# A change to a kernel

A Trainium2 kernel in raw Bass. Each change is traced through the code before it is run; then its result is given, and at the end why.

## The inputs

The reference program's inputs, by name, type and shape:

~~~text
x: float32 [12500, 64]
src: int32 [212500]
dst: int32 [212500]
edge_attr_16: float32 [212500, 16]
L0_gnn_enc_W: float32 [64, 64]
L0_gnn_enc_b: float32 [64]
L0_gnn_msg_W1: float32 [3, 144, 64]
L0_gnn_msg_b1: float32 [3, 64]
L0_gnn_msg_W2: float32 [3, 64, 64]
L0_gnn_msg_b2: float32 [3, 64]
L0_gnn_gru_Wih: float32 [3, 64, 192]
L0_gnn_gru_Whh: float32 [3, 64, 192]
L0_gnn_gru_bih: float32 [3, 192]
L0_gnn_gru_bhh: float32 [3, 192]
L0_gnn_ro_W1: float32 [64, 64]
L0_gnn_ro_b1: float32 [64]
L0_gnn_ro_W2: float32 [64, 64]
L0_gnn_ro_b2: float32 [64]
~~~

## The kernel

This version passes the check below. Parts that the changes do not touch are left out, as marked.

~~~python
import concourse.bass as bass
from concourse import mybir
from contextlib import ExitStack
F32 = mybir.dt.float32
BF16 = mybir.dt.bfloat16
I32 = mybir.dt.int32
U32 = mybir.dt.uint32
U8 = mybir.dt.uint8
ALU = mybir.AluOpType
ACT = mybir.ActivationFunctionType
AX = mybir.AxisListType
LAYERS = 3
HID = 64
EDGE_DIM = 16
NODES = 12500
EDGES = 212500
EDGE_TILES = 8
STEP = EDGE_TILES * 128
STEPS = -(-EDGES // STEP)
WINDOW = 96
KEDGE = WINDOW + 1 + EDGE_DIM
GROUP = 4
GROUPS = STEPS // GROUP
BLOCKS = 2
RUN = EDGE_TILES // BLOCKS
PAIR = 2 * HID
HOT = WINDOW + 2
# ... lines 28 to 32 left out
LOOPS = STEPS // LOOP_STEPS
CHUNK = 468
CPART = CHUNK // 4
CHUNKS = -(-NODES // CHUNK)
LOOPED = CHUNKS - 1
HALF = LOOP_STEPS // 2
NPAD = CHUNKS * CHUNK
NWIN = NPAD + WINDOW
# ... lines 41 to 43 left out
NLAST = (CHUNKS - 1) * CHUNK + LAST_PARTS * 4
END_PARTS = 96
END = NLAST - 2 * END_PARTS
SPANS = [(c * CHUNK, CHUNK // 4, 4) for c in range(CHUNKS - 1)] + [((CHUNKS - 1) * CHUNK, (END - (CHUNKS - 1) * CHUNK) // 4, 4), (END, END_PARTS, 2)]
FAST_CHUNKS = len(SPANS)
# ... lines 49 to 51 left out
GATHER_SLOTS = LOOP_STEPS
# ... lines 53 to 58 left out
ROW_SLOTS = 7
# ... lines 60 to 63 left out
AHEAD_OF = 5
PIECE = (128 - SP_ROWS) // PIECES
SINGLE_SEMS = 4
SINGLES = GROUPS - 1
# ... lines 68 to 74 stand in the diff
GRU_OPS = 6
NORM_OPS = 9
EPS = 1e-5
def build(nc, io):
    with ExitStack() as ctx:
        def sb(name, shape, dt=F32):
            return ctx.enter_context(nc.sbuf_tensor(name, shape, dt))
        def sem(name):
            return ctx.enter_context(nc.semaphore(name))
        p_tab = [nc.dram_tensor(f"p_tab{l}", [NPAD, HID], F32).ap() for l in range(LAYERS)]
        q_tab = [nc.dram_tensor(f"q_tab{l}", [NWIN, HID], F32).ap() for l in range(LAYERS)]
# ... lines 86 to 100 left out
        enc_w1 = sb("enc_w1", [128, 2, 2 * HID])
# ... lines 102 to 104 left out
        w2t_b2 = sb("w2t_b2", [HID, LAYERS, 2 * HID + HID + 1])
        wih = sb("wih", [HID, LAYERS, 3 * HID])
        gate_w = sb("gate_w", [128, LAYERS, 4 * HID])
        sum_w = sb("sum_w", [128, LAYERS, 4 * HID])
        count_w = sb("count_w", [HID + 1, LAYERS, 3 * HID])
# ... lines 110 to 121 left out
        dst_i = sb("dst_i", [128, STEPS, EDGE_TILES], I32)
# ... lines 123 to 136 left out
        flags = sb("flags", [1, 2], I32)
# ... lines 138 to 141 left out
        sums = sb("sums", [128, NWIN + 4])
        x_halves = sums[:, 0:ENC_PAIRS * CHUNK]
        idx_all = sb("idx_all", [128, STEPS, EDGE_TILES], U32)
# ... lines 145 to 151 stand in the diff
        pick = [sb(f"pick{s}", [128, STEP]) for s in range(2)]
        hot_rows = [pick[s][:, 0:GROUP * 128] for s in range(2)]
        windows_sb = sb("windows_sb", [128, GROUP, BLOCKS * PAIR])
        spare = [pick[s][:, GROUP * 128:STEP] for s in range(2)]
        windows_of = [windows_sb[:, s, :] for s in range(GROUP)] + [
            spare[s // 2][:, s % 2 * BLOCKS * PAIR:(s % 2 + 1) * BLOCKS * PAIR] for s in range(GROUP)]
        hot_t_all = windows_sb[:].rearrange("p s f -> p (s f)").bitcast(BF16)
        hot_t = [hot_t_all[:, s * EDGE_TILES * WINDOW:(s + 1) * EDGE_TILES * WINDOW].rearrange("p (g n) -> p g n", n=WINDOW) for s in range(2)]
        source = sb("source", [128, LAYERS, 2, HID])
        zr = sb("zr", [128, CHUNK])
# ... lines 162 to 164 left out
        raw_nodes = zr[0:GROUPS, 0:128].bitcast(I32)
        offsets = p_src[ROW_SLOTS].rearrange("p t f -> p (t f)")[0:GROUPS, 0:128].bitcast(I32)
        first_i = both[0:STEPS // 2, 0:2 * BLOCKS * 128].bitcast(I32)
# ... lines 168 to 171 left out
        folds = sb("folds", [128, BLOCKS, PAIR])
        counts_all = sb("counts", [128, 2 * CHUNK], BF16)
        counts = [counts_all[:, s * GROUP * BLOCKS * 34:(s + 1) * GROUP * BLOCKS * 34].rearrange("p (b c) -> p b c", c=34) for s in range(2)]
        chunk = counts_all[:].bitcast(F32)[:, 0:CHUNK]
        chunk_sum = sb("chunk_sum", [128, CHUNK])
        n_hi = sb("n_hi", [128, CHUNK])
        zdiff = sb("zdiff", [128, CHUNK])
        h_next = sb("h_next", [128, CHUNK])
        spots = zdiff[0:STEPS // 2, 0:2 * STEPS].rearrange("p (k s) -> p k s", k=2)
# ... lines 181 to 188 stand in the diff
        yc = sb("yc", [CPART, 4, HID])
        ysq = sb("ysq", [CPART, 4, HID])
        ysum = sb("ysum", [CPART, 4])
        ymean = sb("ymean", [CPART, 4])
        vsum = sb("vsum", [CPART, 4])
        veps = sb("veps", [CPART, 4])
        sd = sb("sd", [CPART, 4])
        rstd = sb("rstd", [CPART, 4])
        y_out = sb("y_out", [CPART, 4, HID])
        bank = [ctx.enter_context(nc.psum_tensor(f"bank{i}", [128, 512], F32)) for i in range(5)]
        iota_ps = bank[0][:, 0:WINDOW]
        sum_ps = bank[1]
        zr_ps, n_ps, pq_ps = bank[2], bank[3], bank[4]
        work_ps = ctx.enter_context(nc.psum_tensor("work_ps", [128, 3 * EDGE_TILES * HID], F32))
# ... lines 203 to 214 left out
        dst_in = sem("dst_in")
        steps_in = sem("steps_in")
        weights_in = sem("weights_in")
# ... lines 218 to 220 left out
        setup = sem("setup")
        vw_ps = sem("vw_ps")
        vw_sb = sem("vw_sb")
# ... lines 224 to 226 left out
        sums_clear = sem("sums_clear")
# ... lines 228 to 232 left out
        idx_all_in = sem("idx_all_in")
        first_in = sem("first_in")
# ... lines 235 to 255 left out
        enc_in = sem("enc_in")
        x_in = [sem(f"x_in{q}") for q in range(len(X_PIECES))]
        w1_ps = sem("w1_ps")
# ... lines 259 to 265 stand in the diff
        gathered = [sem(f"gathered{s}") for s in range(GATHER_SLOTS)]
        nodes_raw = sem("nodes_raw")
        offsets_made = sem("offsets_made")
# ... lines 269 to 307 left out
            return (k - s) * (each // slots) + each
        def cols(c):
            return bass.ds(c * CHUNK, CHUNK)
# ... lines 311 to 321 stand in the diff
        def settle(eng):
            eng.sem_inc(pace, 1)
        def load_flags(eng):
            eng.wait_ge(windows, 1)
            return (eng.value_load(flags[0:1, 0:1], min_val=1, max_val=MAX_PASSES),
                    eng.value_load(flags[0:1, 1:2], min_val=0, max_val=STEPS + MAX_PASSES))
        def run_slow(eng, l, passes, lead=None, front=None, back=None, trail=None, chunk_begin=None,
                     chunk_stage=None, end_pass=None, end_passes=None):
            k0 = 0 if l == 0 else passes * (l * STEPS)
            last = k0 + passes * STEPS - 1
# ... lines 332 to 366 left out
        def gathers_of(m):
            return LAST_TILES if m == STEPS - 1 else EDGE_TILES - has_singles(m)
        def has_singles(m):
            return m % GROUP == GROUP - 1 and m // GROUP < SINGLES
        def single_rows(eng, kind, l, m, first, n, landed):
            k = l * STEPS + m
            table = p_tab[l].bitcast(U8).rearrange("n b -> (n b)")
# ... lines 374 to 407 left out
        def span_rows(table, c):
            at, p, each = SPANS[c]
            return table[at:at + p * each].rearrange("(p j) f -> p j f", j=each)
        def nodes_of(c):
            return slice(SPANS[c][0], SPANS[c][0] + wide(c))
        def results_of(c):
            return (bank[0] if c == LOOPS else n_ps)[0:SPANS[c][1], 0:SPANS[c][2] * HID]
        def group_bases(eng, kind, g):
            return nc.values_load_multi_w_load_instructions(
                base_i[0:1, GROUP * g:GROUP * (g + 1)], engines=(kind,), min_val=0, max_val=NODES,
                skip_runtime_bounds_check_because="base_i is a destination, at most NODES")[1]
        def parts(c):
            return LAST_PARTS if isinstance(c, int) and c == CHUNKS - 1 else CPART
# ... lines 421 to 427 stand in the diff
        @block.sync
        def _(sp):
            sp.dma_start(enc_wt[HID:128], io["enc_wt"]).then_inc(enc_in, 16)
            sp.dma_start(w1_nodes[HID:128], io["w1_nodes"]).then_inc(enc_in, 16)
# ... lines 432 to 448 stand in the diff
                             first_rel.rearrange("r (s b p) -> r s b p", s=2, b=BLOCKS)[:, :, b]).then_inc(rel_stored, 16)
            sp.wait_ge(zeroed, 1)
            sp.dma_start(q_tab[0][NPAD:NWIN, :], zeros[0:WINDOW, 0:HID]).then_inc(zero_rows, 16)
            for l in range(1, LAYERS):
                sp.dma_start(q_tab[l][NLAST:NWIN, :].rearrange("(p j) f -> p j f", j=2),
                             zeros[0:(NWIN - NLAST) // 2, 0:2 * HID].rearrange("p (j f) -> p j f", j=2)).then_inc(zero_rows, 16)
            passes, slow = load_flags(sp)
            def lead(l, m, k, g, s):
                if s % HALF == 0:
# ... lines 458 to 460 left out
                    sp.dma_start(idx[h][:], io["src"][:, bass.ds(m, HALF), :]).then_inc(idx_in[h], 16)
            def front(l, m, k, g, s):
# ... lines 463 to 467 left out
                sp.dma_start(pick[s][WINDOW + 1:KEDGE, :].rearrange("f (t p) -> f t p", p=128),
                             io["edge_s"][bass.ds(m, 1)].rearrange("o (t f) p -> f (o t) p", f=EDGE_DIM)).then_inc(edge_in[s], 16)
                base = sp.value_load(base_i[0:1, bass.ds(m, 1)], min_val=0, max_val=NODES)
                sp.dma_start(source[0:WINDOW, l, s, :], q_tab[l][bass.ds(base, WINDOW), :]).then_inc(edge_in[s], 16)
# ... lines 472 to 480 left out
            def chunk_stage(l, j, c, last):
                if l == LAYERS - 1 and j == 2:
                    sp.wait_ge(norm, c * NORM_OPS + 1)
                    settle(sp)
                    sp.dma_start(x_rows[0:parts(c)], chunk_rows(io["x_pad"], c, parts(c))).then_inc(xr_in, 16)
# ... lines 486 to 502 left out
            def shift_counts(c):
                sp.wait_ge(kept, last_of(0, c) + 1)
                first = max(SPANS[c][0], 1)
# ... lines 506 to 550 left out
        def _(pool):
# ... lines 552 to 563 left out
            pool.dma_start(enc_w[HID:128, :], io["enc_W"]).then_inc(weights_in, 16)
            pool.dma_start(enc_b[HID:128, :], io["enc_b"]).then_inc(weights_in, 16)
            pool.dma_start(w2t_b2[:], io["w2t_b2"]).then_inc(weights_in, 16)
            pool.dma_start(wih[:], io["wih"]).then_inc(weights_in, 16)
            pool.dma_start(bias_zr[:], io["bih"][0:128, :]).then_inc(weights_in, 16)
            pool.dma_start(bias_hzr[:], io["bhh"][0:128, :]).then_inc(weights_in, 16)
            pool.dma_start(bias_in[:], io["bih"][128:192, :]).then_inc(weights_in, 16)
            pool.dma_start(bias_hn[HID:128, :], io["bhh"][128:192, :]).then_inc(weights_in, 16)
            pool.dma_start(ro_w1[HID:128, :], io["ro_W1"]).then_inc(weights_in, 16)
            pool.dma_start(ro_b1[:], io["ro_b1"]).then_inc(weights_in, 16)
            pool.dma_start(ro_w2b[:], io["ro_w2b"]).then_inc(weights_in, 16)
            for s in range(2):
                pool.dma_start(source[WINDOW:KEDGE, :, s, :], io["w1_edge"]).then_inc(weights_in, 16)
            pool.dma_start(w1_edges[:], io["w1_edges"]).then_inc(weights_in, 16)
            pool.wait_ge(setup, 1)
            pool.dma_start(gate_w[HID:128, :, 0:2 * HID], io["whh"][:, :, 0:2 * HID]).then_inc(weights_in, 16)
            pool.dma_start(gate_w[HID:128, :, 3 * HID:4 * HID], io["whh"][:, :, 2 * HID:3 * HID]).then_inc(weights_in, 16)
            pool.wait_ge(consts, 2)
            ones = (pick[0][WINDOW:128, :], msg[0][:], pick[1][WINDOW:128, :], msg[1][:], hid[HID:HID + 1, :])
            for n, rows in enumerate(ones):
                if n:
# ... lines 585 to 590 stand in the diff
                if s % HALF == 0:
                    pool.wait_ge(idx_in[h], arrivals(k, s, 16, LOOP_STEPS))
                pool.wait_ge(added, slot_free(k, GATHER_SLOTS))
                settle(pool)
                short = isinstance(m, int) and m == STEPS - 1
                for t in range(LAST_TILES if short else EDGE_TILES):
                    rows = LAST_ROWS if short and t == LAST_TILES - 1 else 128
                    pool.indirect_dma_start(
                        out=p_src[s][0:rows, t, :], out_offset=None, in_=p_tab[l][0:NODES, :],
                        in_offset=bass.IndirectOffsetOnAxis(ap=idx[h][0:rows, s % HALF, t:t + 1], axis=0)).then_inc(gathered[s], 16)
            def end_pass(l, w, k):
                pool.wait_ge(added, done(k))
                settle(pool)
                each = 16 * EDGE_TILES * STEPS // GATHER_SLOTS
                pool.inc_swdge_sem(gathered, [each] * (GATHER_SLOTS - 1) + [each - SHORT], mode="sub")
                pool.sem_inc(pass_read, 1)
            with pool.If(slow == 0):
# ... lines 608 to 614 stand in the diff
                        for t in range(gathers_of(m)):
                            rows = LAST_ROWS if m == STEPS - 1 and t == LAST_TILES - 1 else 128
                            pool.indirect_dma_start(
# ... lines 618 to 623 stand in the diff
        @block.tensor
        def _(pe):
            pe.wait_ge(enc_in, 32)
# ... lines 627 to 658 stand in the diff
            for t in range(2):
                last = nc.tensor.matmul(n_ps[0:WINDOW + 1, 0:HID], enc_b_last[HID:128, :], w1_nodes[HID:128, 0, t * HID:(t + 1) * HID],
                                        start=(t == 0), stop=(t == 1))
            last.then_inc(enc_bias_ps, 1)
            pe.wait_ge(enc_bias, 2)
            passes, slow = load_flags(pe)
            def lead(l, m, k, g, s):
# ... lines 666 to 668 left out
                for g in range(EDGE_TILES):
                    last = nc.tensor.transpose(hott_ps[0:WINDOW, g * 128:(g + 1) * 128], hot_t[s][:, g, :], ident[:])
                last.then_inc(flipped, 1)
            def front(l, m, k, g, s):
# ... lines 673 to 676 left out
                for g in range(EDGE_TILES):
                    last = nc.tensor.matmul(pre_ps[s][:, g, :], pick[s][0:KEDGE, g * 128:(g + 1) * 128],
                                            source[0:KEDGE, l, s, :], start=True, stop=True)
                last.then_inc(combined, 1)
            def back(l, m, k, g, s):
# ... lines 682 to 685 left out
                for g in range(EDGE_TILES):
                    last = nc.tensor.matmul(sum_ps[0:HID + 1, 0:WINDOW], msg[s][:, g, :], hot[s][:, g, :],
                                            start=(g == 0), stop=(g == EDGE_TILES - 1))
                last.then_inc(scattered, 1)
# ... lines 690 to 740 left out
            def spread_step(k):
# ... lines 742 to 747 left out
                for b in range(BLOCKS):
                    last = nc.tensor.matmul(fold_ps, folds[:, b, :], hot_all[n % 2][:, s * BLOCKS + b, 1:WINDOW + 1],
# ... lines 750 to 770 left out
            def fast_chunk(l, c, j):
                n, w, here, (_, p, each) = nth(l, c), wide(c), nodes_of(c), SPANS[c]
                if j == 0:
# ... lines 774 to 777 left out
                    if l == 0:
                        first, end = here.start, NLAST if c == LOOPS else here.stop
# ... lines 780 to 824 left out
            with pe.Else():
# ... lines 826 to 830 left out
                pe.wait_ge(vw_sb, LAYERS + 1)
                for l in range(LAYERS):
                    if l == LAYERS - 1:
                        pe.wait_ge(staged, CHUNKS * l + 1)
                    run_slow(pe, l, passes, lead, front, back, None, chunk_begin, chunk_stage)
        @block.scalar
        def _(act):
            act.wait_ge(w1_ps, 1)
            act.wait_ge(zeroed, 2)
            for h in range(2):
# ... lines 841 to 860 stand in the diff
            def lead(l, m, k, g, s):
                s = s % 2
                act.wait_ge(flipped, done(k))
                act.wait_ge(combined, slot_free(k))
                nc.scalar.copy(pick[s][0:WINDOW, :], hott_ps[0:WINDOW, :]).then_inc(pick_ready, 1)
# ... lines 866 to 870 left out
            def chunk_begin(l, c):
                n, w = before(l, c), 4 * parts(c)
                act.wait_ge(gru, n * GRU_OPS + 1)
                if l:
                    act.wait_ge(h_kept, CHUNKS * l + 1)
                settle(act)
                nc.scalar.copy(chunk[HID:128, 0:w], state[HID:128, bass.ds(c * CHUNK, w)]).then_inc(chunk_h_in, 1)
            def chunk_stage(l, j, c, last):
                n, w = before(l, c), 4 * parts(c)
                if j == 0:
                    act.wait_ge(summed, done(last))
                    settle(act)
                    nc.scalar.copy(chunk_sum[0:HID + 1, 0:w], sums[0:HID + 1, bass.ds(c * CHUNK, w)]).then_inc(chunk_in, 1)
                if j == 1:
                    act.wait_ge(gates_ps, n + 1)
                    nc.scalar.activation(zr[:, 0:w], zr_ps[:, 0:w], ACT.Sigmoid, bias=bias_zr[:, l:l + 1]).then_inc(zr_ready, 1)
# ... lines 887 to 889 left out
                if j == 3 and l < LAYERS - 1:
                    act.wait_ge(gru, GRU_OPS * (n + 1) + 1)
                    settle(act)
                    nc.scalar.copy(state[HID:128, bass.ds(c * CHUNK, w)], h_next[HID:128, 0:w]).then_inc(h_kept, 1)
                if j == 4 and l < LAYERS - 1:
                    act.wait_ge(projected, n + 2)
                    act.wait_ge(stored[0], stored_before(l, c))
                    nc.scalar.copy(stage[0:parts(c)].rearrange("p t j f -> p j t f"), pq_view(pq_ps, parts(c))).then_inc(staged, 1)
                    act.wait_ge(staged, n + 2)
                    act.dma_start(chunk_rows(p_tab[l + 1], c, parts(c)), stage[0:parts(c), 0]).then_inc(stored[0], 16)
                    act.dma_start(chunk_rows(q_tab[l + 1][0:NPAD, :], c, parts(c)), stage[0:parts(c), 1]).then_inc(stored[0], 16)
                if j == 4 and l == LAYERS - 1:
                    act.wait_ge(hid_ps, c + 2)
                    act.wait_ge(norm, c * NORM_OPS + 1)
                    nc.scalar.activation(hid[0:HID, 0:w], zr_ps[0:HID, 0:w], ACT.Relu, bias=ro_b1[:]).then_inc(hid_ready, 1)
# ... lines 905 to 907 left out
                if j == 7 and l == LAYERS - 1:
# ... lines 909 to 914 left out
                    else:
                        act.dma_start(chunk_rows(io["out"][0:(CHUNKS - 1) * CHUNK, :], c), y_out[:]).then_inc(out_done, 16)
            def fast_chunk(l, c, j):
                n, w, (at, p, each) = nth(l, c), wide(c), SPANS[c]
                if j == 0:
                    act.wait_ge(kept, last_of(l, c) + 1)
                    nc.scalar.copy(chunk_sum[0:HID, 0:w], sums[0:HID, at + 1:at + 1 + w])
                    nc.scalar.copy(chunk_sum[HID:128, 0:w], sums[HID:128, at:at + w]).then_inc(chunk_in, 1)
                if j == 1:
                    act.wait_ge(gates_ps, n + 1)
                    nc.scalar.activation(zr[:, 0:w], zr_ps[:, 0:w], ACT.Sigmoid, bias=bias_zr[:, l:l + 1]).then_inc(zr_ready, 1)
                if j == 2:
                    act.wait_ge(gru, GRU_OPS * n + 3)
# ... lines 928 to 934 stand in the diff
                    act.dma_start(span_rows(p_tab[l + 1], c), stage[0:p, 0, 0:each]).then_inc(stored[0], 16)
                    act.dma_start(span_rows(q_tab[l + 1], c), stage[0:p, 1, 0:each]).then_inc(stored[0], 16)
                if j == 4 and l == LAYERS - 1:
                    act.wait_ge(hid_ps, c + 1)
                    nc.scalar.activation(hid[0:HID, 0:w], zr_ps[0:HID, 0:w], ACT.Relu, bias=ro_b1[:]).then_inc(hid_ready, 1)
# ... lines 940 to 942 left out
                if j == 7 and l == LAYERS - 1:
                    act.wait_ge(norm, (c + 1) * NORM_OPS)
                    if c == FAST_CHUNKS - 1:
# ... lines 946 to 950 left out
                    else:
                        act.dma_start(span_rows(io["out"], c), y_out[0:p, 0:each]).then_inc(out_done, 16)
            def windows_ahead(l, n, g):
                bases = group_bases(act, mybir.EngineType.Activation, g)
                for j in range(GROUP):
                    here = q_tab[l][bass.ds(bases[j] + AHEAD, REACH), :]
                    pairs = bass.AP(here.tensor, here.offset, [[HID, REACH], [1, PAIR]])
                    act.dma_start(windows_of[GROUP * (n % 2) + j][REACH:ROWS, PAIR:2 * PAIR], pairs).then_inc(ahead_in[n % 2], 16)
            with act.If(slow == 0):
                act.wait_ge(enc_bias, 2)
                for l in range(LAYERS):
# ... lines 962 to 966 left out
                    for at, n in ((windows_sb[:].rearrange("p s f -> p (s f)"), 2 * GROUP), (spare[0], GROUP), (spare[1], GROUP)):
                        act.dma_start(at[ROWS:ROWS + 1, :].rearrange("o (n f) -> o n f", f=PAIR), row.to_broadcast([1, n, PAIR])).then_inc(bias_rows, 16)
# ... lines 969 to 984 left out
                act.wait_ge(out_done, 16 * (FAST_CHUNKS + 1))
            with act.Else():
# ... lines 987 to 991 left out
                act.dma_start(state[HID:128, 0:NPAD], io["x_t"]).then_inc(state_in, 16)
                act.wait_ge(vw_sb, LAYERS)
                nc.scalar.copy(sum_w[HID:HID + 1, :, 0:3 * HID], count_w[HID:HID + 1]).then_inc(vw_sb, 1)
# ... lines 995 to 997 left out
                act.wait_ge(out_done, 16 * (CHUNKS + 2))
        @block.vector
        def _(dve):
            nc.vector.memset(zeros[:], 0.0).then_inc(zeroed, 1)
            nc.vector.memset(gate_w[:], 0.0)
            nc.vector.memset(sum_w[:], 0.0).then_inc(setup, 1)
            nc.vector.memset(enc_w1[0:HID, 1, :], 0.0)
# ... lines 1005 to 1011 stand in the diff
            nc.vector.tensor_reduce(block_low[:], blocks, AX.X, ALU.min)
# ... lines 1013 to 1018 stand in the diff
            steps_on = ident[0:STEPS // 2, 0:STEPS // 2].unsqueeze(2).to_broadcast([STEPS // 2, STEPS // 2, 2])
            for k in range(2):
                last = nc.vector.tensor_tensor(spots[:, k, :].rearrange("p (i j) -> p i j", j=2), steps_on,
                                               low_high[:, k, :].unsqueeze(1).to_broadcast([STEPS // 2, STEPS // 2, 2]), ALU.mult)
            last.then_inc(reduced, 1)
            runs = dst_i[:].rearrange("p s (b g) -> p (s b) g", g=RUN)
            dve.wait_ge(dst_in, 16)
            nc.vector.tensor_tensor(masks[:, :, 1, :], runs, runs[:, :, 0:1].to_broadcast([128, STEPS * BLOCKS, RUN]),
                                    ALU.subtract).then_inc(prepared, 1)
            dve.wait_ge(first_in, 16)
            nc.vector.tensor_tensor(first_rel.rearrange("p (j e) -> p j e", j=2), first_i.rearrange("p (j e) -> p j e", j=2),
# ... lines 1030 to 1056 left out
            def link(op):
                chain[0] += 1
                op.then_inc(setup, 1)
                dve.wait_ge(setup, chain[0])
# ... lines 1061 to 1079 left out
            dve.wait_ge(weights_in, 16 * WEIGHTS)
            dve.wait_ge(enc_bias, 1)
            nc.vector.tensor_copy(enc_b_last[HID:128, WINDOW:WINDOW + 1], enc_b[HID:128, :])
            nc.vector.tensor_tensor(bias_zr[:], bias_zr[:], bias_hzr[:], ALU.add).then_inc(bias_ready, 1)
            nc.vector.tensor_scalar(masks[:, :, 0, :], masks[:, :, 1, :], -1.0, 1.0, ALU.mult, ALU.add).then_inc(prepared, 1)
# ... lines 1085 to 1098 stand in the diff
                return rel[:, bass.ds(m, 1), :].rearrange("p o g -> p (o g)").unsqueeze(2).to_broadcast([128, EDGE_TILES, WINDOW])
            node = iota_ps.unsqueeze(1).to_broadcast([128, EDGE_TILES, WINDOW])
            def lead(l, m, k, g, s):
# ... lines 1102 to 1108 left out
            def back(l, m, k, g, s):
# ... lines 1110 to 1113 left out
                landed = arrivals(g, r, 16 * EDGE_TILES, GATHER_SLOTS)
                dve.wait_ge(gathered[r], landed - SHORT * shorts if r == GATHER_SLOTS - 1 else landed)
                dve.wait_ge(combined, done(k))
                dve.wait_ge(msg_ready, slot_free(k))
                nc.vector.tensor_tensor(pre[s][:], pre_ps[s][:], p_src[r][:], ALU.add).then_inc(added, 1)
# ... lines 1119 to 1125 left out
            def end_pass(l, w, k):
# ... lines 1127 to 1129 left out
                nc.vector.tensor_scalar(start_f[:], start_f[:], float(WINDOW), None, ALU.add).then_inc(window_step, 1)
                dve.wait_ge(window_step, (passes + 1) * l + w + 1)
                nc.vector.tensor_scalar(base_i[:], start_f[:], float(NODES), None, ALU.min).then_inc(windows, 1)
# ... lines 1133 to 1146 left out
            def chunk_stage(l, j, c, last):
# ... lines 1148 to 1170 left out
                if j == 5 and l == LAYERS - 1:
# ... lines 1172 to 1174 left out
                    nc.vector.tensor_tensor(y[0:p], pq_ps[0:p, 0:4 * HID].rearrange("p (j f) -> p j f", j=4), x_rows[0:p], ALU.add).then_inc(norm, 1)
# ... lines 1176 to 1194 left out
            def make_hot(n):
                g = n % GROUPS
                first = rel_first[:, GROUP * g:GROUP * (g + 1), :].rearrange("p s b -> p (s b)").unsqueeze(2).to_broadcast([128, GROUP * BLOCKS, HOT])
                nc.vector.tensor_tensor(hot_all[n % 2][:], first, spots_ps.unsqueeze(1).to_broadcast([128, GROUP * BLOCKS, HOT]), ALU.is_equal)
# ... lines 1199 to 1202 left out
                    nc.vector.tensor_copy(counts[n % 2][:, :, 32:34], run_counts[:].rearrange("p (b j) -> p b j", j=2))
            def make_hot_t(n):
                rows = hot_rows[n % 2][0:ROWS, :]
# ... lines 1206 to 1216 stand in the diff
                    dve.wait_ge(act_singles[n % SINGLE_SEMS], 16 * (128 - SP_ROWS) * (n // SINGLE_SEMS + 1))
                dve.wait_ge(mixed, k + 1)
                nc.vector.tensor_tensor(rows, edge_ps[k % 2], rows, ALU.add).then_inc(with_edge, 1)
# ... lines 1220 to 1235 left out
            def keep(k, base):
# ... lines 1237 to 1241 left out
                nc.vector.tensor_tensor(sums[:, here], fold_ps, sums[:, here], ALU.add).then_inc(kept, 1)
            def fast_chunk(l, c, j):
# ... lines 1244 to 1250 left out
                if j == 1:
                    dve.wait_ge(chunk_in, n + 1)
                    nc.vector.memset(sums[:, at:at + (w if c < FAST_CHUNKS - 1 else w + 4)], 0.0).then_inc(gru, 1)
# ... lines 1254 to 1257 left out
                    nc.vector.tensor_tensor(npre[:, 0:w], n_ps[0:HID, 0:w], rn[:, 0:w], ALU.add).then_inc(gru, 1)
                if j == 2:
                    dve.wait_ge(n_ready, n + 1)
                    nc.vector.tensor_tensor(n_ps[0:HID, 0:w], state[HID:128, here], n_ps[HID:128, 0:w], ALU.subtract).then_inc(gru, 1)
                    dve.wait_ge(gru, g0 + 4)
                    nc.vector.tensor_tensor(zdiff[HID:128, 0:w], zr[0:HID, 0:w], n_ps[0:HID, 0:w], ALU.mult).then_inc(gru, 1)
                    dve.wait_ge(gru, g0 + 5)
                    nc.vector.tensor_tensor(state[HID:128, here], n_ps[HID:128, 0:w], zdiff[HID:128, 0:w], ALU.add).then_inc(gru, 1)
# ... lines 1266 to 1283 left out
                if j == 6 and l == LAYERS - 1:
# ... lines 1285 to 1287 left out
                    dve.wait_ge(norm, n0 + 8)
                    if c:
                        dve.wait_ge(out_done, c * 16)
# ... lines 1291 to 1297 stand in the diff
                for s in range(2):
                    last = nc.vector.memset(spare[s], 0.0)
                last.then_inc(windows_clear, 1)
# ... lines 1301 to 1304 left out
                nc.vector.tensor_tensor(rel_first[:], dst_i[:].rearrange("p s (b g) -> p s b g", g=RUN)[:, :, :, 0],
# ... lines 1306 to 1311 left out
                dve.wait_ge(nodes_raw, 16)
                all_stored(dve, 0, FAST_CHUNKS)
                nc.vector.tensor_scalar(offsets, raw_nodes, float(ROW_BYTES), None, ALU.mult).then_inc(offsets_made, 1)
# ... lines 1315 to 1346 left out
def kernel(**inputs):
# ... lines 1348 to 1358 left out
    src = pad(a["src"], padded)[place]
    dst = pad(a["dst"], padded, NODES)
# ... lines 1361 to 1368 left out
    w2t_b2 = np.zeros((HID, LAYERS, 2 * HID + HID + 1), np.float32)
    for at in (0, HID):
        w2t_b2[:, :, at:at + HID] = a["msg_W2"].transpose(2, 0, 1)
    for at in (2 * HID + 32, 2 * HID + 34, 2 * HID + HID):
# ... lines 1373 to 1400 left out
    io = {}
    for name, v in arrays.items():
# ... lines 1403 to 1406 left out
        io[name] = nc.dram_tensor(f"in_{name}", v.shape, dt, kind="ExternalInput").ap()
    io["out"] = nc.dram_tensor("out", (NODES, HID), F32, kind="ExternalOutput").ap()
# ... lines 1409 to 1411 left out
~~~

## The check

Each version is built for the chip and then run in the instruction-level simulator with its race detector on. The run must end, and the outputs must be finite and agree with the reference within bounds. A version can fail by a data race, a semaphore race, a deadlock, NaN or inf, wrong values, a read of memory that it has not written, or a refusal by the build. The simulator fills memory that was never written with NaN and refuses most reads of bytes that still belong to an earlier tile.

## Change 1, to the kernel above

~~~diff
--- before.py
+++ after.py
@@ -68,7 +68,12 @@
 PAIRS = CHUNKS // 2
 X_PIECES = [(0, 1), (1, 4), (4, 9), (9, 14)]
 ENC_PAIRS = PAIRS + 1
-RANGES_AFTER = 10
+RANGES_AFTER = 20
+UNITS = 2 * ENC_PAIRS
+STAGES = 4
+ENC_STORED = 16 * UNITS // STAGES
+FUSED_AFTER = 6
+PRE = 4
 WEIGHTS = 16
 ONES = 6
 assert CHUNKS == 2 * PAIRS + 1 and LOOPED == LOOPS
@@ -145,7 +150,7 @@
         idx = [sb(f"idx{h}", [128, HALF, EDGE_TILES], U32) for h in range(2)]
         p_src_all = sb("p_src", [128, GATHER_SLOTS, EDGE_TILES, HID])
         p_src = [p_src_all[:, s] for s in range(GATHER_SLOTS)]
-        dst_steps = p_src_all[0:STEPS // 2, 0:4].rearrange("p s g f -> p (s g f)").bitcast(I32).rearrange("p (j e) -> p j e", j=2)
+        dst_steps = sums[0:STEPS // 2, ENC_PAIRS * CHUNK:ENC_PAIRS * CHUNK + 2 * STEP].bitcast(I32).rearrange("p (j e) -> p j e", j=2)
         hot_all = [sb(f"hot{s}", [128, GROUP * BLOCKS, HOT]) for s in range(2)]
         hot = [hot_all[s][:].rearrange("p b n -> p (b n)")[:, 0:EDGE_TILES * WINDOW].rearrange("p (g n) -> p g n", n=WINDOW) for s in range(2)]
         hot_ones = [hot_all[s][:].rearrange("p b n -> p (b n)").bitcast(BF16).rearrange("p (b n h) -> p b n h", n=HOT, h=2)[:, :, :, 1] for s in range(2)]
@@ -181,8 +186,7 @@
         units = h_next[:, 0:128]
         rn, npre, diff = n_hi[0:HID, :], zdiff[0:HID, :], h_next[0:HID, :]
         stage = sb("stage", [CPART, 2, 4, HID])
-        enc_stage = [p_src_all[0:CPART, 4 + 2 * s:6 + 2 * s].rearrange("p a g f -> p (a g f)").rearrange(
-            "p (h t j f) -> p h t j f", h=2, t=2, j=4) for s in range(2)]
+        enc_stage = [p_src_all[0:CPART, 4 + s].rearrange("p g f -> p (g f)").rearrange("p (h j f) -> p h j f", h=2, j=4) for s in range(STAGES)]
         hid = sb("hid", [HID + 1, CHUNK])
         x_rows = sb("x_rows", [CPART, 4, HID])
         y = sb("y", [CPART, 4, HID])
@@ -259,7 +263,9 @@
         w1_sb = sem("w1_sb")
         enc_projected = sem("enc_projected")
         enc_staged = sem("enc_staged")
-        stored = [sem(f"stored{s}") for s in range(2)]
+        stored = [sem(f"stored{s}") for s in range(STAGES)]
+        idx_first_in = sem("idx_first_in")
+        ahead = [sem(f"ahead{s}") for s in range(PRE)]
         idx_in = [sem(f"idx_in{h}") for h in range(2)]
         edge_in = [sem(f"edge_in{s}") for s in range(2)]
         pace = sem("pace")
@@ -311,11 +317,12 @@
         def before(l, c):
             return c + l * CHUNKS
         def stored_before(l, c):
-            return 32 * (c + CHUNKS * l + ENC_PAIRS // 2)
+            return 32 * (c + CHUNKS * l) + ENC_STORED
         def all_stored(eng, l, chunks=CHUNKS):
-            eng.wait_ge(stored[0], 32 * (chunks * l + ENC_PAIRS // 2))
+            eng.wait_ge(stored[0], 32 * chunks * l + ENC_STORED)
             if l == 0:
-                eng.wait_ge(stored[1], 32 * (ENC_PAIRS // 2))
+                for s in range(1, STAGES):
+                    eng.wait_ge(stored[s], ENC_STORED)
         def enc_rows(table, i):
             rows = table.rearrange("(c p j) f -> p c (j f)", p=CPART, j=4)
             return rows[:, i::ENC_PAIRS]
@@ -421,7 +428,8 @@
         def chunk_rows(table, c, n=CPART):
             rows = table.rearrange("(c p j) f -> c p j f", p=CPART, j=4)
             return rows[bass.ds(c, 1), 0:n].rearrange("o p j f -> (o p) j f")
-        enc_ps_of = [(sum_ps, zr_ps), (n_ps, pq_ps)]
+        enc_ps_of = [sum_ps, zr_ps, n_ps, pq_ps]
+        fused_ps = [work_ps[:, 512 * l:512 * (l + 1)] for l in range(LAYERS)]
         def pq_view(ps, n=CPART):
             return ps[0:n, :].rearrange("p (j t f) -> p j t f", j=4, t=2)
         block = ctx.enter_context(nc.Block())
@@ -432,17 +440,23 @@
             for q in range(len(X_PIECES)):
                 piece = slice(X_PIECES[q][0] * CHUNK, X_PIECES[q][1] * CHUNK)
                 sp.dma_start(x_halves[:, piece], io["x_halves"][:, piece]).then_inc(x_in[q], 16)
-            sp.dma_start(dst_steps, io["dst_steps"]).then_inc(steps_in, 16)
-            sp.dma_start(dst_i[:], io["dst"]).then_inc(dst_in, 16)
-            sp.dma_start(first_i, io["dst_first"]).then_inc(first_in, 16)
-            sp.dma_start(idx_all[:], io["src"]).then_inc(idx_all_in, 16)
-            sp.dma_start(raw_nodes, io["src_single"]).then_inc(nodes_raw, 16)
-            for i in range(ENC_PAIRS):
+            sp.dma_start(idx_all[:, 0:PRE, :], io["src"][:, 0:PRE, :]).then_inc(idx_first_in, 16)
+            for u in range(UNITS):
+                i, s = u % ENC_PAIRS, u % STAGES
                 halves = 2 if i + ENC_PAIRS < CHUNKS else 1
-                sp.wait_ge(enc_staged, i + 1)
+                table = p_tab[0] if u < ENC_PAIRS else q_tab[0][0:NPAD, :]
+                sp.wait_ge(enc_staged, u + 1)
                 settle(sp)
-                for t, table in enumerate((p_tab[0], q_tab[0][0:NPAD, :])):
-                    sp.dma_start(enc_rows(table, i), enc_stage[i % 2][:, 0:halves, t].rearrange("p h j f -> p h (j f)")).then_inc(stored[i % 2], 16)
+                sp.dma_start(enc_rows(table, i), enc_stage[s][:, 0:halves].rearrange("p h j f -> p h (j f)")).then_inc(stored[s], 16)
+                if u == 1:
+                    sp.dma_start(dst_steps, io["dst_steps"]).then_inc(steps_in, 16)
+                if u == 4:
+                    sp.dma_start(dst_i[:], io["dst"]).then_inc(dst_in, 16)
+                if u == 7:
+                    sp.dma_start(first_i, io["dst_first"]).then_inc(first_in, 16)
+                if u == ENC_PAIRS:
+                    sp.dma_start(idx_all[:, PRE:, :], io["src"][:, PRE:, :]).then_inc(idx_all_in, 16)
+                    sp.dma_start(raw_nodes, io["src_single"]).then_inc(nodes_raw, 16)
             sp.wait_ge(first_done, 1)
             for b in range(BLOCKS):
                 sp.dma_start(rel_tab[b].rearrange("(r s p) -> r s p", s=2, p=128),
@@ -585,6 +599,14 @@
                     pool.wait_ge(cleared, n)
                 nc.gpsimd.memset(rows, 1.0).then_inc(cleared, 1)
             nc.gpsimd.memset(state[0:HID, :], 0.0).then_inc(cleared, 1)
+            pool.wait_ge(idx_first_in, 16)
+            for s in range(STAGES):
+                pool.wait_ge(stored[s], 16 * len(range(s, ENC_PAIRS, STAGES)))
+            for m in range(PRE):
+                for t in range(gathers_of(m)):
+                    pool.indirect_dma_start(
+                        out=p_src[m][:, t, :], out_offset=None, in_=p_tab[0][0:NODES, :],
+                        in_offset=bass.IndirectOffsetOnAxis(ap=idx_all[:, m, t:t + 1], axis=0)).then_inc(ahead[m], 16)
             passes, slow = load_flags(pool)
             def lead(l, m, k, g, s):
                 h = s // HALF
@@ -608,7 +630,7 @@
                 pool.wait_ge(idx_all_in, 16)
                 for l in range(LAYERS):
                     all_stored(pool, l, FAST_CHUNKS)
-                    for m in range(STEPS):
+                    for m in range(0 if l else PRE, STEPS):
                         k, r = l * STEPS + m, (l * STEPS + m) % ROW_SLOTS
                         if k >= ROW_SLOTS:
                             pool.wait_ge(joined, k - ROW_SLOTS + 1)
@@ -618,6 +640,9 @@
                                 out=p_src[r][0:rows, t, :], out_offset=None, in_=p_tab[l][0:NODES, :],
                                 in_offset=bass.IndirectOffsetOnAxis(ap=idx_all[0:rows, m, t:t + 1], axis=0)).then_inc(gathered[r], 16)
             with pool.Else():
+                for m in range(PRE):
+                    pool.wait_ge(ahead[m], 16 * gathers_of(m))
+                pool.wait_ge(idx_first_in, 16)
                 for l in range(LAYERS):
                     all_stored(pool, l)
                     run_slow(pool, l, passes, lead, end_pass=end_pass)
@@ -627,32 +652,31 @@
             nc.tensor.matmul(pq_ps[:, 0:2 * HID], enc_wt[HID:128].rearrange("d h k -> d (h k)"), w1_nodes[HID:128, 0, :],
                              start=True, stop=True).then_inc(w1_ps, 1)
             pe.wait_ge(w1_sb, 1)
-            for i in range(ENC_PAIRS):
+            for u in range(UNITS):
+                i, t = u % ENC_PAIRS, u // ENC_PAIRS
                 for q, (first, end) in enumerate(X_PIECES):
-                    if i == first:
+                    if u == first:
                         pe.wait_ge(x_in[q], 16)
-                if i == RANGES_AFTER:
+                if u == FUSED_AFTER:
+                    pe.wait_ge(weights_in, 16 * WEIGHTS)
+                    for l in range(LAYERS):
+                        nc.tensor.matmul(fused_ps[l][:, 0:3 * HID], w2t_b2[:, l, 0:2 * HID], wih[:, l, :], start=True, stop=True)
+                        nc.tensor.matmul(fused_ps[l][0:HID + 1, 4 * HID:7 * HID], w2t_b2[:, l, 2 * HID:], wih[:, l, :], start=True, stop=True).then_inc(vw_ps, 1)
+                if u == RANGES_AFTER:
+                    pe.wait_ge(vw_sb, LAYERS)
                     pe.wait_ge(reduced, 1)
                     for k, ps in enumerate((low_ps, high_ps)):
                         nc.tensor.matmul(ps, units[0:STEPS // 2, :], spots[:, k, :], start=True, stop=True)
                     pe.wait_ge(apart_done, 1)
                     nc.tensor.matmul(apart_ps, units, apart[:], start=True, stop=True).then_inc(ranges_ps, 1)
-                if i >= 2:
-                    pe.wait_ge(enc_staged, i - 1)
+                if u >= STAGES:
+                    pe.wait_ge(enc_staged, u - STAGES + 1)
                 xv = x_halves[:, cols(i)].rearrange("q (p j) -> q j p", j=4)
                 for j in range(4):
-                    at = j % 2 * 4 * HID
-                    last = nc.tensor.matmul(enc_ps_of[i % 2][j // 2][0:CPART, at:at + 4 * HID], xv[:, j, :],
-                                            enc_w1[:].rearrange("q h n -> q (h n)"), start=True, stop=True)
+                    last = nc.tensor.matmul(enc_ps_of[u % STAGES][0:CPART, j * PAIR:(j + 1) * PAIR], xv[:, j, :],
+                                            enc_w1[:, :, t * HID:(t + 1) * HID], start=True, stop=True)
                 last.then_inc(enc_projected, 1)
-            pe.wait_ge(enc_staged, ENC_PAIRS)
-            pe.wait_ge(weights_in, 16 * WEIGHTS)
-            for l in range(LAYERS):
-                if l:
-                    pe.wait_ge(vw_sb, l)
-                nc.tensor.matmul(zr_ps[:, 0:3 * HID], w2t_b2[:, l, 0:2 * HID], wih[:, l, :], start=True, stop=True)
-                nc.tensor.matmul(n_ps[0:HID + 1, 0:3 * HID], w2t_b2[:, l, 2 * HID:], wih[:, l, :], start=True, stop=True).then_inc(vw_ps, 1)
-            pe.wait_ge(vw_sb, LAYERS)
+            pe.wait_ge(enc_staged, UNITS)
             pe.wait_ge(cleared, ONES)
             pe.wait_ge(consts, 2)
             pe.wait_ge(bias_ready, 1)
@@ -841,20 +865,19 @@
                 half = slice(h * HID, (h + 1) * HID)
                 last = nc.scalar.copy(enc_w1[half, h, :], pq_ps[half, 0:2 * HID])
             last.then_inc(w1_sb, 1)
-            for i in range(ENC_PAIRS):
-                act.wait_ge(enc_projected, i + 1)
-                if i >= 2:
-                    act.wait_ge(stored[i % 2], 32 * (i // 2))
-                for b, ps in enumerate(enc_ps_of[i % 2]):
-                    last = nc.scalar.copy(enc_stage[i % 2][:, :, :, 2 * b:2 * b + 2, :].rearrange("p h t j f -> p j h t f"),
-                                          ps[0:CPART, :].rearrange("p (j h t f) -> p j h t f", j=2, h=2, t=2))
-                last.then_inc(enc_staged, 1)
-            act.wait_ge(setup, 1)
-            for l in range(LAYERS):
-                act.wait_ge(vw_ps, l + 1)
-                nc.scalar.copy(sum_w[:, l, 0:3 * HID], zr_ps[:, 0:3 * HID])
-                nc.scalar.copy(gate_w[WINDOW - HID:HID, l, 0:3 * HID], n_ps[WINDOW - HID:HID, 0:3 * HID])
-                nc.scalar.copy(count_w[HID:HID + 1, l, :], n_ps[HID:HID + 1, 0:3 * HID]).then_inc(vw_sb, 1)
+            for u in range(UNITS):
+                act.wait_ge(enc_projected, u + 1)
+                if u >= STAGES:
+                    act.wait_ge(stored[u % STAGES], 16 * (u // STAGES))
+                nc.scalar.copy(enc_stage[u % STAGES].rearrange("p h j f -> p j h f"),
+                               enc_ps_of[u % STAGES][0:CPART, :].rearrange("p (j h f) -> p j h f", j=4, h=2)).then_inc(enc_staged, 1)
+                if u == FUSED_AFTER:
+                    act.wait_ge(setup, 1)
+                    for l in range(LAYERS):
+                        act.wait_ge(vw_ps, l + 1)
+                        nc.scalar.copy(sum_w[:, l, 0:3 * HID], fused_ps[l][:, 0:3 * HID])
+                        nc.scalar.copy(gate_w[WINDOW - HID:HID, l, 0:3 * HID], fused_ps[l][WINDOW - HID:HID, 4 * HID:7 * HID])
+                        nc.scalar.copy(count_w[HID:HID + 1, l, :], fused_ps[l][HID:HID + 1, 4 * HID:7 * HID]).then_inc(vw_sb, 1)
             passes, slow = load_flags(act)
             act.wait_ge(cleared, ONES)
             act.wait_ge(bias_ready, 1)
@@ -928,7 +951,7 @@
                     nc.scalar.activation(n_ps[HID:128, 0:w], npre[:, 0:w], ACT.Tanh, bias=bias_in[:, l:l + 1]).then_inc(n_ready, 1)
                 if j == 4 and l < LAYERS - 1:
                     act.wait_ge(projected, n + 1)
-                    act.wait_ge(stored[0], 32 * (n + ENC_PAIRS // 2))
+                    act.wait_ge(stored[0], 32 * n + ENC_STORED)
                     nc.scalar.copy(stage[0:p, :, 0:each].rearrange("p t j f -> p j t f"),
                                    zr_ps[0:p, 0:each * PAIR].rearrange("p (j t f) -> p j t f", j=each, t=2)).then_inc(staged, 1)
                     act.wait_ge(staged, n + 1)
@@ -1005,7 +1028,7 @@
             nc.vector.memset(enc_w1[HID:128, 0, :], 0.0).then_inc(zeroed, 1)
             nc.vector.memset(enc_b_last[HID:128, :], 0.0).then_inc(enc_bias, 1)
             nc.vector.memset(units, 1.0)
-            nc.vector.memset(sums[:, ENC_PAIRS * CHUNK:], 0.0).then_inc(sums_clear, 1)
+            nc.vector.memset(sums[:, ENC_PAIRS * CHUNK + 2 * STEP:], 0.0).then_inc(sums_clear, 1)
             dve.wait_ge(consts, 2)
             dve.wait_ge(steps_in, 16)
             blocks = dst_steps.rearrange("p j (b e) -> p j b e", b=BLOCKS)
@@ -1013,6 +1036,7 @@
             nc.vector.tensor_reduce(block_high[:], blocks, AX.X, ALU.max).then_inc(ranged, 1)
             nc.vector.memset(outside_n[:], 0.0)
             dve.wait_ge(ranged, 1)
+            nc.vector.memset(sums[:, ENC_PAIRS * CHUNK:ENC_PAIRS * CHUNK + 2 * STEP], 0.0).then_inc(sums_clear, 1)
             nc.vector.tensor_reduce(low_high[:, 0, :], block_low[:], AX.X, ALU.min)
             nc.vector.tensor_reduce(low_high[:, 1, :], block_high[:], AX.X, ALU.max).then_inc(extremes, 1)
             dve.wait_ge(extremes, 1)
@@ -1085,14 +1109,14 @@
             nc.vector.tensor_scalar(row_step[:], row_f[:], float(REACH), float(REACH - AHEAD), ALU.is_ge, ALU.mult).then_inc(prepared, 1)
             dve.wait_ge(prepared, 6)
             nc.vector.tensor_tensor(row_f[:], row_f[:], row_step[:], ALU.subtract).then_inc(prepared, 1)
-            dve.wait_ge(enc_projected, ENC_PAIRS)
+            dve.wait_ge(enc_projected, UNITS)
             for i in range(2):
                 nc.vector.memset(sums[:, ENC_PAIRS // 2 * CHUNK * i:ENC_PAIRS // 2 * CHUNK * (i + 1)], 0.0).then_inc(sums_clear, 1)
             dve.wait_ge(enc_bias_ps, 1)
             for s in range(2):
                 last = nc.vector.tensor_tensor(source[WINDOW:WINDOW + 1, 0, s, :], source[WINDOW:WINDOW + 1, 0, s, :], n_ps[WINDOW:WINDOW + 1, 0:HID], ALU.add)
             last.then_inc(enc_bias, 1)
-            dve.wait_ge(sums_clear, 3)
+            dve.wait_ge(sums_clear, 4)
             dve.wait_ge(bias_ready, 1)
             passes, slow = load_flags(dve)
             def rel_of(m):
@@ -1206,11 +1230,14 @@
                 dve.wait_ge(rows_in[n % 2], 32 * (n // 2 + 1))
                 nc.vector.tensor_tensor(rows, rows, row_ps[0:ROWS, :].to_broadcast([ROWS, GROUP * 128]), ALU.is_equal).then_inc(hot_t_made, 1)
             def landed(k):
-                return 16 * sum(gathers_of(j % STEPS) for j in range(k % ROW_SLOTS, k + 1, ROW_SLOTS))
+                return 16 * sum(gathers_of(j % STEPS) for j in range(k % ROW_SLOTS, k + 1, ROW_SLOTS) if j >= PRE)
             def edge_sums(k):
                 r = k % ROW_SLOTS
                 rows = p_src[r].rearrange("p t f -> p (t f)")
-                dve.wait_ge(gathered[r], landed(k))
+                if k < PRE:
+                    dve.wait_ge(ahead[k], 16 * gathers_of(k))
+                else:
+                    dve.wait_ge(gathered[r], landed(k))
                 if has_singles(k % STEPS):
                     n = nth_single(k // STEPS, k % STEPS)
                     dve.wait_ge(sp_singles[n % SINGLE_SEMS], 16 * SP_ROWS * (n // SINGLE_SEMS + 1))
@@ -1291,7 +1318,7 @@
                     nc.vector.tensor_tensor(y_out[0:p, 0:each], yc[0:p, 0:each], rstd[0:p, 0:each].unsqueeze(2).to_broadcast([p, each, HID]), ALU.mult).then_inc(norm, 1)
             with dve.If(slow == 0):
                 last_masks = masks[:, STEPS * BLOCKS - 1]
-                dve.wait_ge(enc_staged, ENC_PAIRS)
+                dve.wait_ge(enc_staged, UNITS)
                 nc.vector.tensor_copy(spots_ps, iota_i[:]).then_inc(in_psum, 1)
                 dve.wait_ge(cleared, ONES)
                 nc.vector.memset(windows_sb[:], 0.0)
~~~

### Trace

1. The hunks, in order.
   - Constants: RANGES_AFTER 20, UNITS, STAGES, ENC_STORED, FUSED_AFTER, PRE.
   - `dst_steps` moves from `p_src` slots 0:4 into `sums`.
   - `enc_stage` becomes four one-slot buffers.
   - `stored` grows to four; `idx_first_in` and `ahead` are new.
   - `stored_before` and `all_stored` are recounted.
   - `enc_ps_of` is four single banks; `fused_ps` lies in `work_ps`.
   - SP: per-unit stores, input loads spread among them.
   - Pool: early gathers, `range(PRE, STEPS)` in layer 0, waits in Else.
   - PE and ACT: 28 units, fused weights at unit 6.
   - ACT `fast_chunk`: recounted wait.
   - DVE: split memset of `sums`, wait of 4, `landed`, `edge_sums`, `enc_staged` UNITS.

2. Numbers. STEPS = ceil(212500/1024) = 208 and CHUNKS = ceil(12500/468) = 27. PAIRS = 13, ENC_PAIRS = 14, UNITS = 28, ENC_STORED = 16·28/4 = 112. `LOOPED == LOOPS` gives 26 = 208/LOOP_STEPS, so LOOP_STEPS and GATHER_SLOTS are 8. `sums` has 12636+96+4 = 12736 columns.

3. `dst_steps` covers `sums` columns 6552 to 8600. `x_halves` ends at 6552 and the first tail memset now starts at 8600, so the DMA overlaps neither. Could the later memset of 6552:8600 erase it before both reductions read it? `block_high` carries `.then_inc(ranged, 1)` and follows `block_low` on the same in-order engine; `dve.wait_ge(ranged, 1)` precedes the memset. The DMA's write is ordered by `steps_in`. `sums_clear` counts 1+1+2 = 4, which is the new wait.

4. `enc_stage[s]` is slot 4+s with 8·64 = 512 floats, equal to h·j·f = 2·4·64. Slots 4 to 7 stay inside the eight, and gathers ahead use slots 0 to 3, so these do not meet. `offsets` in slot 7 is written after `all_stored`, which now waits for all four semaphores.

5. Encoder operands. For unit u, `i, t = u % 14, u // 14`. The moving operand `enc_w1[:, :, t*HID:(t+1)*HID]` is [128, 2, 64], 128 elements in two runs, against an output of [117, 128] columns. Is a three-dimensional moving operand legal? The element counts agree, partitions come from dim 0, and the step is a plain free-dimension step. The Trainium skill's SBUF page allows later dims as element steps along the partition; the builder's shape check is not printed, which leaves a small residue. Columns come out as (h, f) for each j, which ACT's `"p (j h f) -> p j h f"` reads back correctly. Each bank takes four 128-column writes, 512 fp32, exactly one bank; none accumulates, so a start flag clearing bits costs nothing.

6. Bank reuse. Unit 4 writes `sum_ps` after `enc_staged` 1, unit 15 writes `pq_ps` after 12 (unit 11 staged), unit 27 after 24. Unit 3 is the first to write `pq_ps` again, after `w1_sb`, by which point ACT has read the initial product. Good.

7. Staging reuse. ACT's unit 4 waits for `stored[0]` 16, unit 16 for 64, unit 27 for `stored[3]` 96. Each equals all the earlier units of that slot, so one store at most is in flight per semaphore. The DMA page's warning that two transfers in flight can fill each other's count therefore does not bite.

8. SP's table. Units 0 to 13 write `p_tab[0]`, 14 to 27 `q_tab[0]`. For i = 13, `halves` is 1 and `rows[:, 13::14]` has one chunk, so shapes match; for i = 0 it is chunks 0 and 14.

9. Early gathers. `len(range(s, 14, 4))` is 4, 4, 3, 3: waits of 64, 64, 48, 48. Could a `q_tab` store complete the 64 on `stored[0]`? Unit 16's store follows ACT's unit 16, which waits for 64 itself; unit 14's copy waits for `stored[2]` 48. The whole of `p_tab[0]` is thus landed before any gather. Index columns 0:4 come under `idx_first_in`. Slots 0 to 3 no longer hold `dst_steps`.

10. Gather counts. `gathers_of(3)` is 7, since 3 % 4 == 3, and both Pool and DVE use that function with `ahead`. In `landed`, k = 7 sums only j = 7; k = 4 sums j = 4; k = 208 (slot 5) sums from 5. Pool issues exactly j ≥ 4 on `gathered`. The k = 7 gather into slot 0 waits for `joined` 1, which depends on DVE having passed `ahead[0]`. The slow path waits for all four `ahead` totals before it overwrites the slots, and its `gathered` counts are untouched.

11. Fused weights. `fused_ps[l]` is bank l of `work_ps`; columns 0:192 and 256:448 do not overlap. `vw_ps` is raised by the second matmul, and PE writes finish in order, so ACT reads bank l only after both and while PE is in another bank. Is anything else in `work_ps` then? The aliases are in lines left out. PE itself waits for `vw_sb` 3 before the range matmuls at unit 20, so those cannot meet ACT's reads. The iota and spots uses of other views are mostly behind `enc_staged` UNITS or the flags; no printed line puts live data there by unit 6.

12. Neighbours of the fused block. ACT waits for `setup` 1 before writing `gate_w`; the Pool DMAs take partitions 64 to 127, ACT 32 to 63. The removed `pe.wait_ge(vw_sb, LAYERS)` survives at unit 20.

13. Deadlock? PE at unit 6 needs 16 weight DMAs: eleven, two `source`, `w1_edges`, two `gate_w`, all issued before Pool's new waits. ACT's unit 6 needs PE's unit 6, whose fused matmuls were issued first. At unit 20 PE needs `reduced` and `apart_done`. DVE reaches them on loads issued by SP at units 1, 4 and 7 (`steps_in`, `dst_in`, `first_in`), all earlier. Pool waits only for units up to 13. No cycle appears.

14. Later counts. Layer 0 needs `stored[0]` 112; ACT's chunk n waits for 32n + 112, two stores per chunk. `all_stored(l)` matches 32·chunks·l + 112. DVE clears columns 0:6552 after `enc_projected` 28, the last PE read of `x_halves`.

15. No fault is established. The riskiest new access is the gather ahead from `p_tab[0]` into `p_src[0..3]` while `q_tab` stores continue; `pool.wait_ge(stored[s], 16 * len(range(s, ENC_PAIRS, STAGES)))`, with ACT's per-slot wait, closes it. The residue is the unprinted aliases of `work_ps` and the builder's view of the split moving operand. The forecast is a pass.

Verdict before the run: it passes the check (chance of passing: 86 in 100).

### Result

The version passed the check. It also gave the right result on a Trainium2 chip.

## Why change 1 passed

A near version failed with a data race:

~~~text
RaceCondition: Single-core race (core 0)
WRITE(p_src) without proper synchronization with prior op READ(p_src) that updates stored0 to 112, but this WRITE only waited on stored0 >= 64. Both are SDMA packets (numbered per (queue, engine) ring, over the whole run, in the order their producers registered them): prior is packets on HWDGE queue of SP (qSPDynamicHW) engines 0,1,2,3,4,5,6,7,8,9,10,11,12 (#36 on engine 0); current is packets on SWDGE queue 0 (qPoolDynamic) engines 0,1,2,3,4,5,6,7,8,9,10,11,12,13,14,15 (#47 on engine 0): different DMA queues, and nothing but a waited semaphore orders packets across queues. Remedy: wait the ea [cut]
[cut]
~~~

From that version to this one:

~~~diff
--- before.py
+++ after.py
@@ -630,6 +630,5 @@
                 pool.wait_ge(idx_all_in, 16)
                 for l in range(LAYERS):
-                    if l:
-                        all_stored(pool, l, FAST_CHUNKS)
+                    all_stored(pool, l, FAST_CHUNKS)
                     for m in range(0 if l else PRE, STEPS):
                         k, r = l * STEPS + m, (l * STEPS + m) % ROW_SLOTS
~~~

The layout is tightest where staging slots become gather slots. `enc_stage[s]` is `p_src_all[0:CPART, 4 + s]`, and SP's stores read the four buffers until unit 27 (buffer s last at unit 24 + s). Layer 0's first fast gathers, m = 4, 5, 6, write `p_src[4]`, `p_src[5]`, `p_src[6]`: staging buffers 0, 1, 2. Because k < 7, `if k >= ROW_SLOTS` gives them no wait on `joined`.

What holds them back is `all_stored(pool, l, FAST_CHUNKS)`. At l = 0 it waits for `ENC_STORED` = 16·28/4 = 112 on all four `stored` semaphores, so every store has finished reading. The change extends this helper from two semaphores to four; the call itself also stands in the earlier passing kernel.

The near version put the call under `if l:`. Pool was then left with the early gathers' `stored[0]` wait of 16·4 = 64. The message says so: a read of `p_src` that "updates stored0 to 112" against a write that "only waited on stored0 >= 64". The value 112 is that semaphore's seventh store, unit 24, into `q_tab[0]`. The colliding gather is likely m = 4; the message does not name it.

The rule is in the message, and the Trainium skill's DMA page agrees: only a waited completion semaphore orders DMAs on different queues. The near version on a chip: not run.

The trace in hindsight. The forecast was right, but no step traced the deciding overlap, gathers m = 4 to 6 into staging slots 4 to 6. Step 4 tested the staging slots against the early gathers (slots 0 to 3) and against `offsets` in slot 7; step 10 went on to k = 7 in slot 0. Step 14 counted `all_stored` correctly without saying what it guards, and step 15 gave its emphasis to slots 0 to 3.

Step 13 is false in "Pool waits only for units up to 13": that holds for the early gathers, but `all_stored` at l = 0 waits for 112 on four semaphores, all 28 units.

Steps 10 (`joined`), 11 (`work_ps` aliases) and 13 (`apart_done`) rested on left-out lines. The build accepted the split moving operand doubted in step 5, and the checker reported no `work_ps` conflict.

To carry over. When early gathers are given a partial wait on staging stores, check each later gather slot that aliases a staging buffer, and find the wait that covers the last store reading that buffer.
